# GNN layer kernel: in-degree embedding rows for the first 40 windows moved from gathers to one-hot matmuls, with re-cut edge segments and a re-tuned side-work schedule

A Trainium2 kernel in raw Bass, reviewed for correctness before it was run.

## The reference

~~~python
import numpy as np
import jax
import jax.numpy as jnp
def _softmax(x, axis=-1):
    return jax.nn.softmax(x, axis=axis)
def _gelu(x):
    return jax.nn.gelu(x, approximate=True)
def _silu(x):
    return jax.nn.silu(x)
def _sigmoid(x):
    return jax.nn.sigmoid(x)
def _layernorm(x, axis=-1, eps=1e-05):
    m = jnp.mean(x, axis=axis, keepdims=True)
    v = jnp.var(x, axis=axis, keepdims=True)
    return (x - m) / jnp.sqrt(v + eps)
def _scatter_add(tgt, idx, src, axis=0):
    return tgt.at[idx].add(src)
def _segment_sum(src, seg, n):
    return jax.ops.segment_sum(src, seg, n)
kernel_name = 'mk_gnn_preln_d1_gnn_r8_6732b0'
def setup_inputs(seed: int=0):
    np.random.seed(seed)
    _w = jnp.asarray
    def _rec_inputs():
        import jax
        import jax.numpy as jnp
        _gk = jax.random.key(seed)
        x = -0.0003713 + 1 * jax.random.normal(jax.random.fold_in(_gk, 1), (12500, 256), jnp.float32)
        _s = jax.random.randint(jax.random.fold_in(_gk, 2), (100000,), 0, 12500, jnp.int32)
        _d = jax.random.randint(jax.random.fold_in(_gk, 3), (100000,), 0, 12500, jnp.int32)
        _loop = jnp.arange(12500, dtype=jnp.int32)
        src = jnp.concatenate([_s, _d, _loop])
        dst = jnp.concatenate([_d, _s, _loop])
        _o = jnp.argsort(dst, stable=True)
        src = src[_o]
        dst = dst[_o]
        edge_attr_128 = 9.41057e-06 + 1 * jax.random.normal(jax.random.fold_in(_gk, 11), (212500, 128), jnp.float32)
        node_vec1 = jax.random.uniform(jax.random.fold_in(_gk, 13), (12500, 1), jnp.float32, 0.0, 0.999973)
        node_vec1_n2 = jax.random.uniform(jax.random.fold_in(_gk, 14), (12500, 1), jnp.float32, 0.0, 0.999973)
        return (x, src, dst, edge_attr_128, node_vec1, node_vec1_n2)
    x, src, dst, edge_attr_128, node_vec1, node_vec1_n2 = _rec_inputs()
    def _L0_gnn_setup():
        import jax, jax.numpy as jnp
        import numpy as np
        NUM_NODES = 6250
        NUM_EDGES = 200000
        NODE_DIM = 256
        EDGE_DIM = 128
        MAX_IN_DEGREE = 512
        MAX_OUT_DEGREE = 512
        key = jax.random.key(seed)
        ks = jax.random.split(key, 12)
        x = jax.random.normal(ks[0], (NUM_NODES, NODE_DIM), dtype=jnp.float32)
        edge_index = jax.random.randint(ks[1], (2, NUM_EDGES), 0, NUM_NODES, dtype=jnp.int64 if jax.config.read('jax_enable_x64') else jnp.int32)
        edge_attr = jax.random.normal(ks[2], (NUM_EDGES, EDGE_DIM), dtype=jnp.float32)
        voronoi_values = jax.random.uniform(ks[3], (NUM_NODES, 1), dtype=jnp.float32)
        centralities = jax.random.uniform(ks[4], (NUM_NODES, 1), dtype=jnp.float32)
        z_in = jax.random.normal(ks[5], (MAX_IN_DEGREE, NODE_DIM), dtype=jnp.float32)
        z_out = jax.random.normal(ks[6], (MAX_OUT_DEGREE, NODE_DIM), dtype=jnp.float32)
        W_cent = jax.random.normal(ks[7], (1, NODE_DIM), dtype=jnp.float32) * 0.5
        b_cent = jnp.zeros((NODE_DIM,), dtype=jnp.float32)
        W_vor = jax.random.normal(ks[8], (1, NODE_DIM), dtype=jnp.float32) * 0.5
        b_vor = jnp.zeros((NODE_DIM,), dtype=jnp.float32)
        W_sum = jax.random.normal(ks[9], (EDGE_DIM, NODE_DIM), dtype=jnp.float32) * (1.0 / np.sqrt(EDGE_DIM))
        b_sum = jnp.zeros((NODE_DIM,), dtype=jnp.float32)
        return {'x': x, 'edge_index': edge_index, 'edge_attr': edge_attr, 'voronoi_values': voronoi_values, 'centralities': centralities, 'z_in': z_in, 'z_out': z_out, 'W_cent': W_cent, 'b_cent': b_cent, 'W_vor': W_vor, 'b_vor': b_vor, 'W_sum': W_sum, 'b_sum': b_sum}
    _L0_gnn_all = _L0_gnn_setup()
    _L0_gnn_in = {k: v for k, v in _L0_gnn_all.items() if k in ('z_in', 'z_out', 'W_cent', 'b_cent', 'W_vor', 'b_vor', 'W_sum', 'b_sum')}
    del _L0_gnn_all
    return {'x': x, 'src': src, 'dst': dst, 'edge_attr_128': edge_attr_128, 'node_vec1': node_vec1, 'node_vec1_n2': node_vec1_n2, 'L0_gnn_z_in': _L0_gnn_in['z_in'], 'L0_gnn_z_out': _L0_gnn_in['z_out'], 'L0_gnn_W_cent': _L0_gnn_in['W_cent'], 'L0_gnn_b_cent': _L0_gnn_in['b_cent'], 'L0_gnn_W_vor': _L0_gnn_in['W_vor'], 'L0_gnn_b_vor': _L0_gnn_in['b_vor'], 'L0_gnn_W_sum': _L0_gnn_in['W_sum'], 'L0_gnn_b_sum': _L0_gnn_in['b_sum']}
def reference(x, src, dst, edge_attr_128, node_vec1, node_vec1_n2, L0_gnn_z_in, L0_gnn_z_out, L0_gnn_W_cent, L0_gnn_b_cent, L0_gnn_W_vor, L0_gnn_b_vor, L0_gnn_W_sum, L0_gnn_b_sum):
    import jax
    import jax.numpy as jnp
    def _L0_gnn_ref(x, edge_index, edge_attr, voronoi_values, centralities, z_in, z_out, W_cent, b_cent, W_vor, b_vor, W_sum, b_sum):
        import jax, jax.numpy as jnp
        import numpy as np
        NUM_NODES = 6250
        NUM_EDGES = 200000
        NODE_DIM = 256
        EDGE_DIM = 128
        MAX_IN_DEGREE = 512
        MAX_OUT_DEGREE = 512
        num_nodes = x.shape[0]
        src = edge_index[0]
        dst = edge_index[1]
        ones = jnp.ones_like(src, dtype=jnp.int32)
        in_deg = jnp.minimum(jax.ops.segment_sum(ones, dst, num_segments=num_nodes), MAX_IN_DEGREE - 1)
        out_deg = jnp.minimum(jax.ops.segment_sum(ones, src, num_segments=num_nodes), MAX_OUT_DEGREE - 1)
        edge_proj = edge_attr @ W_sum + b_sum
        sum3d = jax.ops.segment_sum(edge_proj, src, num_segments=num_nodes)
        cent_term = jax.nn.sigmoid(centralities @ W_cent + b_cent)
        vor_term = jax.nn.sigmoid(voronoi_values @ W_vor + b_vor)
        return x + z_in[in_deg] + z_out[out_deg] + cent_term + vor_term + sum3d
    edge_index = jnp.stack([src, dst])
    h = jnp.maximum(_layernorm(x, axis=-1), 0.0)
    x = x + _L0_gnn_ref(h, edge_index, edge_attr_128, node_vec1, node_vec1_n2, L0_gnn_z_in, L0_gnn_z_out, L0_gnn_W_cent, L0_gnn_b_cent, L0_gnn_W_vor, L0_gnn_b_vor, L0_gnn_W_sum, L0_gnn_b_sum)
    return x
_drawn_inputs = setup_inputs
def setup_inputs(seed=0):
    import zlib
    import numpy as np
    out = dict(_drawn_inputs(seed))
    spreads = {'L0_gnn_b_cent': (0.0, 2.0), 'L0_gnn_b_vor': (0.0, 2.0), 'L0_gnn_b_sum': (0.0, 0.1)}
    factors = {'node_vec1': 8.0, 'node_vec1_n2': 8.0, 'L0_gnn_W_cent': 4.116, 'L0_gnn_W_vor': 4.361}
    for name, (base, spread) in spreads.items():
        noise = np.random.default_rng([zlib.crc32(name.encode()), seed]).standard_normal(out[name].shape)
        drawn = base * np.exp(spread * noise) if base else spread * noise
        out[name] = jnp.asarray(drawn.astype(out[name].dtype))
    for name, factor in factors.items():
        out[name] = (out[name] * factor).astype(out[name].dtype)
    return out
~~~

## The kernel before

This version passed the check below.

Parts that the change does not touch are left out, as marked.

~~~python
from contextlib import ExitStack
import concourse.bass as bass
from concourse import mybir
ALU = mybir.AluOpType
AXIS = mybir.AxisListType
ACT = mybir.ActivationFunctionType
F32 = mybir.dt.float32
BF16 = mybir.dt.bfloat16
F16 = mybir.dt.float16
I32 = mybir.dt.int32
P = 128
TABLES = 0
QUAD = 4
LOAD_TILES = 5
EDGE_SLOTS = 6
NODE_P = 125
WIDE_P = 112
STORE_WINDOWS = 5
X_WINDOWS = 5
HEAD = 160
EPS = 1e-5
SEGMENT_QUADS = (40, 150, 105, 70, 51)
ROW_GROUPS = (2, 2, 2, 2, 2)
SORT_WINDOWS = 100
PIECE_SLOTS = 11
HOT_SLOTS = 6
PIECE_AHEAD = 3
PIECE_LAG = 5
PIECE_END = 6
ROWS_LOADED = 4
GROUPS_LOADED = 8
FOLD_LAG = 2
PIECE_BANKS = 3
GATHERS = 15
GUEST_GATHERS = 18
GUEST_LEAD = 12
INDEX_RING = 8
INDEX_FIRST = 2
HOT_RING = 3
COUNT_RING = 3
LOAD_AHEAD = 4
ROW_SLOTS = 55
REST_STORE = 6
REST_LOAD = 10
MARK = 2.0 ** 18
COUNT_LAG = 3
TURN_LAG = 4
PRODUCT_LAG = 5
BIAS_LAG = 5
ADD_LAG = 7
Z_LAG = 9
BACK = 28
BACK_LAG = 25
COUNTED = 2
BUDGET = 5.5
BACKLOG = 2.0
BASE = (0.8, 1.4, 2.5)
COST = {"keys": (8.0, 0.0, 0.0), "totals": (0.42, 0.43, 0.0), "starts": (2.0, 0.0, 0.0), "lists": (8.0, 2.0, 0.0),
        "hist": (0.85, 1.1, 0.0), "stats": (0.62, 0.0, 0.0), "degrees": (2.0, 0.0, 0.0), "indegrees": (0.3, 0.0, 0.0),
        "clear": (0.0, 0.0, 2.5), "node": (2.3, 0.0, 1.3), "piece2": (0.78, 0.75, 0.0)}
def gnn_kernel(nc, x, src, dst, edge, cent, vor, z_in, z_out, w_cent, b_cent, w_vor, b_vor, w_sum, b_sum,
               tables, out):
    N, D = x.shape
    E, F = edge.shape
    DEG = z_in.shape[0]
    KZ = DEG // P
    FULL = E // P
    REST = E - FULL * P
    NT = FULL + (REST > 0)
    NQ = -(-NT // QUAD)
    NW = N // NODE_P
    SW = SORT_WINDOWS
    LOC = NODE_P
    ROW, SUM, KEY = F + 2, F + 1, F + 1
    NTP = NQ * QUAD
    NLOAD = FULL // LOAD_TILES
# ... lines 77 to 79 left out
    NS = len(SEGMENT_QUADS)
    CLEARS = 5
    GUESTS = NW - ROW_SLOTS
    assert GUESTS <= ROW_SLOTS and GUESTS % X_WINDOWS == 0 and ROW_SLOTS % X_WINDOWS == 0 and X_WINDOWS == STORE_WINDOWS
    batches = ((0, GUESTS), (GUESTS, NW))
    REST_PARTS = GUESTS // X_WINDOWS
    X_ORDER = list(range(ROW_SLOTS // X_WINDOWS, NW // X_WINDOWS)) + list(range(REST_PARTS, ROW_SLOTS // X_WINDOWS)) + list(
# ... lines 87 to 96 left out
    GMAX = max(ROW_GROUPS)
    pieces = [edges_in[s] // rows_in[s] + SW for s in range(NS)]
    piece0 = [sum(pieces[:s]) for s in range(NS + 1)]
    CMAX = max(pieces)
    assert CMAX <= 512
    area = [nc.dram_tensor(f"sorted{s}", (edges_in[s] + rows_in[s], ROW), F32).ap() for s in range(NS)]
# ... lines 103 to 107 left out
    KEYS = len(key_chunks)
    SRC_KEYS = 3
    assert HEAD >= SEGMENT_QUADS[0] * QUAD
    side = [[] for _ in range(NQ)]
    todo = {"totals": [(segment_of(h), ("totals", h, 0)) for h in range(quad0[1], NQ)],
            "piece": [(s, ("piece", s, c)) for s in range(NS - 1) for c in range(pieces[s])],
            "hist": [(0, ("hist", n, 0)) for n in range(NQ)] + [(0, ("indegrees", 0, 0))],
            "node": [x for b, (j0, j1) in enumerate(batches) for x in [(0, ("degrees", b, 0))]
                     + [(0, ("node", j, (j > j0) + 2 * (j < j1))) for j in range(j0, j1 + 1)]],
            "stats": [(0, ("stats", j, 0)) for j in range(NW)]}
    KEYS1 = quad0[1] + KEYS - SRC_KEYS
    STATS0 = quad0[1] + 40
    backlog = [0.0, 0.0, 0.0]
    def cost(item):
        return COST[f"piece{ROW_GROUPS[item[1]]}" if item[0] == "piece" else item[0]]
    def put(q, item):
        side[q].append(item)
        for e in range(3):
            backlog[e] += cost(item)[e]
    put(8, ("lists", 0, 0))
    for i in range(CLEARS):
        put(2 + 4 * i, ("clear", i, 0))
    for i in range(1, SRC_KEYS):
        put(3 * i, ("keys", i, 0))
    for i in range(SRC_KEYS, KEYS):
        put(quad0[1] + i - SRC_KEYS, ("keys", i, 0))
    for s in range(1, NS):
        put(quad0[s] - 4, ("starts", s, 0))
        put(quad0[s] + PIECE_LAG + 1, ("lists", s, 0))
    backlog = [0.0, 0.0, 0.0]
    for q in range(2, NQ):
        s = segment_of(q)
        for e in range(3):
            backlog[e] = max(0.0, backlog[e] + BASE[e] - BUDGET)
        left = [x for x in todo["totals"] if x[0] == s + 1]
        if left and q >= quad0[s] + 10:
            for _ in range(min(-(-len(left) // max(1, quad0[s + 1] - 5 - q)), len(left))):
                put(q, todo["totals"].pop(0)[1])
        ready = max((o for o in range(NS - 1) if q >= quad0[o + 1] + PIECE_LAG), default=-1)
        left = [x for x in todo["piece"] if x[0] <= ready]
        if left:
            end = quad0[ready + 2] + PIECE_LAG if ready + 2 < NS else NQ + PIECE_END
            for _ in range(min(-(-len(left) // max(1, end - q)), len(left))):
                put(q, todo["piece"].pop(0)[1])
        for _ in range(2):
            j = NW - len(todo["stats"])
            if j < NW and q >= (STATS0 if j < GUESTS else max(x_quad[j // X_WINDOWS], STATS0) + 12):
                put(q, todo["stats"].pop(0)[1])
        for line in ("node", "hist"):
            while q >= KEYS1 and todo[line]:
                kind, b, part = todo[line][0][1]
                if kind == "degrees" and NW - len(todo["stats"]) < (GUESTS, NW)[b]:
                    break
                if max(backlog[e] + min(COST[kind][e], BUDGET) for e in range(3)) > BUDGET + BACKLOG:
                    break
                put(q, todo[line].pop(0)[1])
                if kind == "node" and part % 2 and b % X_WINDOWS == 0 and b <= GUESTS:
                    out_quad[b // X_WINDOWS - 1] = q + REST_STORE
                    x_quad[X_ORDER.index(b // X_WINDOWS - 1)] = q + REST_LOAD
                if kind in ("node", "degrees"):
                    break
    assert not todo["totals"] and not todo["stats"]
    after = [x[1] for kind in ("piece", "hist", "node") for x in todo[kind]]
    side_ahead = [side[q] for q in range(PIECE_AHEAD, NQ)]
    side_ahead = [sum(side[0:PIECE_AHEAD + 1], [])] + side_ahead[1:] + [after] + [[] for _ in range(PIECE_AHEAD - 1)]
    assert len(side_ahead) == NQ
    ahead = pieces[NS - 1] - SW
    tail_adds = sorted([(4 + w * (ahead + 20) // ROW_SLOTS if w < ROW_SLOTS
                         else ahead + BACK_LAG + (w - ROW_SLOTS) * (NW - BACK_LAG - 5) // GUESTS, "z_in", w) for w in range(NW)]
                       + [(ahead + BIAS_LAG + w, "bias", w) for w in range(NW)]
                       + [(ahead + ADD_LAG + w, "product", w) for w in range(NW)]
                       + [(ahead + Z_LAG + w, "z_out", w) for w in range(NW)])
    added = {(kind, w): n + 1 for n, (_, kind, w) in enumerate(tail_adds)}
    guests = [("z_in", w) for _, kind, w in tail_adds if kind == "z_in" and w >= ROW_SLOTS]
    others = [(kind, w) for _, kind, w in tail_adds if kind == "z_out" or kind == "z_in" and w < ROW_SLOTS]
    step_of = {(kind, w): at for at, kind, w in tail_adds}
    lead = {g: step_of[g] - ahead if n < GUEST_GATHERS else GUEST_LEAD for n, g in enumerate(guests)}
    z_order = sorted(guests + others, key=lambda g: (step_of[g] - lead.get(g, 0), g[0] == "z_out"))
    ring_of = {g: (ring, n, order_) for ring, order_ in enumerate((others, guests)) for n, g in enumerate(order_)}
    store_start = list(range(0, SW - STORE_WINDOWS + 1, STORE_WINDOWS)) + [SW - 2, SW]
    with ExitStack() as ctx:
        def sb(name, shape, dt=F32):
            return ctx.enter_context(nc.sbuf_tensor(name, shape, dt))
        def sem(name):
            return ctx.enter_context(nc.semaphore(name))
# ... lines 193 to 202 left out
        src_w = sb("src_w", [P, NTP], BF16)
        hot_dh = sb("hot_dh", [P, COUNT_RING, 2, LOC, 2], BF16)
        hot_dl = sb("hot_dl", [P, COUNT_RING, 2, NW, 2], BF16)
        dst_parts = sb("dst_parts", [P, 2, NTP], BF16)
        gate_normed = sb("gate_normed", [P, 6 * D])
        gate = gate_normed[:, 0:4 * D].rearrange("p (b n) -> p b n", b=2)
        normed = gate_normed[:, 4 * D:6 * D].rearrange("p (b n) -> p b n", b=2)
        hot_w = sb("hot_w", [P, HOT_RING, 2, SW, 2], BF16)
        hot_t = sb("hot_t", [P, COUNT_RING, 2, SW, 2], BF16)
        z_places = ([z_rows[:, i, :] for i in range(GATHERS)],
                    [area_[:, i * D:(i + 1) * D] for area_ in (dst_parts[:, :, :].rearrange("p k t -> p (k t)").bitcast(F32),
                                                               key_f, gate_normed) for i in range(GUEST_GATHERS // 3)])
        ident = sb("ident", [P, P])
        before_b = sb("before_b", [P, P], BF16)
        after_b = sb("after_b", [P, P], BF16)
        unmark_b = sb("unmark_b", [P, P], BF16)
        ones_b = sb("ones_b", [P, P], BF16)
        ones_f = sb("ones_f", [P, 1])
        mark_col = sb("mark_col", [P, 1])
# ... lines 222 to 253 left out
        bank = [ctx.enter_context(nc.psum_tensor(f"bank{i}", [P, 512], F32)) for i in range(8)]
        ps_rank = bank[0][:, 0:SW * QUAD]
        ps_total = bank[1]
        ps_piece = [bank[2], bank[3], bank[5]]
        iota_ps = bank[4][:, 0:LOC]
        iota_pair = bank[4][:, P:P + LOC].bitcast(BF16).rearrange("p (n t) -> p n t", t=2)
        ps_in_count = bank[6][0:LOC, 0:NW]
        ps_sumT = bank[0:2]
        ps_y = bank[6:8]
        ps_gate = bank[7][0:NODE_P, 0:2 * D]
        s_src_in = sem("s_src_in")
        s_dst_in = sem("s_dst_in")
        s_const_in = sem("s_const_in")
        s_fill_out = sem("s_fill_out")
        s_edge = [sem(f"s_edge{i}") for i in range(EDGE_SLOTS)]
        s_edge_last = sem("s_edge_last")
        s_x = [sem(f"s_x{i}") for i in range(NW // X_WINDOWS)]
        s_scatter = [sem(f"s_scatter{i}") for i in range(EDGE_SLOTS)]
        s_scatter_last = sem("s_scatter_last")
        s_piece_in = [sem(f"s_piece_in{i}") for i in range(PIECE_SLOTS)]
# ... lines 274 to 301 left out
        s_hot_n = sem("s_hot_n")
        s_piece = sem("s_piece")
        s_summed = sem("s_summed")
        s_hot = sem("s_hot")
        s_count = sem("s_count")
        s_mean = sem("s_mean")
        s_var = sem("s_var")
        s_root = sem("s_root")
        s_deg = sem("s_deg")
        s_in_deg = sem("s_in_deg")
        s_out_deg = sem("s_out_deg")
        s_pre = sem("s_pre")
        s_norm = sem("s_norm")
        s_gate = sem("s_gate")
        s_node = sem("s_node")
        s_y = sem("s_y")
        s_added = sem("s_added")
        def by_partition(ap):
            return ap.rearrange("(p w) d -> p w d", w=NW)
# ... lines 321 to 330 left out
        class Rows:
            def __init__(self, eng, engine, s):
                self.eng, self.engine, self.s, self.values = eng, engine, s, []
            def load(self, c):
                eng, s = self.eng, self.s
                n = piece0[s] + c
                if c == 0:
                    eng.wait_ge(s_fill_out, 16 * NS)
                    wait_scattered(eng, min(quad0[s + 1] * QUAD, NT))
                    eng.wait_ge(s_lists, s + 1)
                if c % ROWS_LOADED == 0:
# ... lines 342 to 351 left out
        def _(sp):
            sp.dma_start(src_i[:, 0:FULL], src[0:FULL * P].rearrange("(p t) -> p t", p=P)).then_inc(s_src_in, 16)
            def load_edges(g):
                if g >= EDGE_SLOTS:
# ... lines 356 to 361 left out
            for g in range(1, EDGE_SLOTS):
                load_edges(g)
            sp.wait_ge(s_cleared, 1)
            sp.dma_start(edge_last[0:REST, 0:F], edge[FULL * P:E, :]).then_inc(s_edge_last, 16)
            for s in range(NS):
                sp.dma_start(area[s][edges_in[s]:edges_in[s] + rows_in[s], :].rearrange("(p k) f -> p (k f)", p=P),
                             fill[:, 0:ROW_GROUPS[s] * ROW]).then_inc(s_fill_out, 16)
            for k, v in enumerate((cent, vor)):
                sp.dma_start(vec_cols[0:NODE_P, k, :], v.rearrange("(p w) o -> p (w o)", w=NW)).then_inc(s_const_in, 16)
            for k, v in enumerate((w_cent, w_vor, b_cent, b_vor, b_sum)):
                row = v if k < 2 else v.rearrange("(o d) -> o d", o=1)
                sp.dma_start(rows_b[:, k, :], row[0].partition_broadcast(P)).then_inc(s_const_in, 16)
            sp.dma_start(w_sb[:, :], w_sum).then_inc(s_const_in, 16)
            def x_windows(j):
                i = X_ORDER[j]
                w0, w1 = i * X_WINDOWS, (i + 1) * X_WINDOWS
                at = w0 % ROW_SLOTS
                if i < REST_PARTS:
                    sp.wait_ge(s_guest[i], 32)
                for p0, p1 in ((0, WIDE_P), (WIDE_P, NODE_P)):
                    sp.dma_start(base[p0:p1, at:at + X_WINDOWS, :], by_partition(x)[p0:p1, w0:w1, :]).then_inc(s_x[j], 16)
            def guests_out(i):
                w0 = ROW_SLOTS + i * X_WINDOWS
                sp.wait_ge(s_node, (i + 1) * X_WINDOWS)
                for p0, p1 in ((0, WIDE_P), (WIDE_P, NODE_P)):
                    sp.dma_start(by_partition(out)[p0:p1, w0:w0 + X_WINDOWS, :],
                                 base[p0:p1, i * X_WINDOWS:(i + 1) * X_WINDOWS, :]).then_inc(s_guest[i], 16)
            def guests_in(i):
                w0 = ROW_SLOTS + i * X_WINDOWS
                sp.wait_ge(s_out[i], 32)
                for p0, p1 in ((0, WIDE_P), (WIDE_P, NODE_P)):
                    sp.dma_start(base[p0:p1, i * X_WINDOWS:(i + 1) * X_WINDOWS, :],
                                 by_partition(out)[p0:p1, w0:w0 + X_WINDOWS, :]).then_inc(s_guest[i], 16)
            rows = [Rows(sp, mybir.EngineType.SP, s) for s in range(NS)]
            for q in range(NQ):
                for g in range(EDGE_SLOTS, NLOAD):
                    if -(-(g - EDGE_SLOTS + 1) * LOAD_TILES // QUAD) + LOAD_AHEAD == q:
                        load_edges(g)
                if q == x_quad[0]:
                    sp.wait_ge(s_keys, KEYS)
                for j, at in enumerate(x_quad):
                    if at == q:
                        x_windows(j)
                for i, at in enumerate(out_quad):
                    if at == q:
                        guests_out(i)
                for what, s, i in side_ahead[q]:
                    if what == "piece":
                        rows[s].load(i)
            for c in range(pieces[NS - 1]):
                rows[NS - 1].load(c)
                i, left = divmod(c - ahead - BACK, X_WINDOWS)
                if left == 0 and 0 <= i < REST_PARTS:
                    guests_in(i)
            for stored in s_out:
                sp.wait_ge(stored, 32)
            sp.wait_ge(s_out_late, 32 * (len(store_start) - 1 - REST_PARTS))
        @block.gpsimd
        def _(pool):
            g = nc.gpsimd
            g.iota(pid[:, :], pattern=[[0, 1]], base=0, channel_multiplier=1,
                   allow_small_or_imprecise_dtypes=True).then_inc(s_made, 1)
            g.iota(iota_n[:, :], pattern=[[1, P]], base=0, channel_multiplier=0,
                   allow_small_or_imprecise_dtypes=True).then_inc(s_made, 1)
            g.iota(iota_h[:, :, :], pattern=[[1, LOC], [0, 2]], base=0, channel_multiplier=0,
                   allow_small_or_imprecise_dtypes=True).then_inc(s_made, 1)
            g.iota(iota_c[:, :], pattern=[[1, CMAX]], base=0, channel_multiplier=0,
                   allow_small_or_imprecise_dtypes=True).then_inc(s_made, 1)
            for q in range(NQ):
                pool.wait_ge(s_index, q + 1)
                for t in tiles(q):
                    c = q * QUAD + t
                    index = pos_i[:, q % INDEX_RING, t:t + 1]
                    rows = area[segment_of(q)][:, :]
                    if c < FULL:
                        load, slot, at = c // LOAD_TILES, c // LOAD_TILES % EDGE_SLOTS, c % LOAD_TILES
                        if at == 0:
                            pool.wait_ge(s_row_key, load + 1)
                        g.indirect_dma_start(rows, bass.IndirectOffsetOnAxis(index, 0), edge_ring[:, slot, at, :],
                                             None).then_inc(s_scatter[slot], 16)
                    else:
                        pool.wait_ge(s_row_key, NLOAD + 1)
                        g.indirect_dma_start(rows, bass.IndirectOffsetOnAxis(index[0:REST, :], 0),
                                             edge_last[0:REST, :], None).then_inc(s_scatter_last, 16)
            pool.wait_ge(s_in_deg, 1)
            wait_scattered(pool, NT)
            pool.wait_ge(s_node, NW)
            for kind, w in z_order:
                ring, n, order_ = ring_of[kind, w]
                places, landed = z_places[ring], s_z_row[ring]
                table, index = {"z_in": (z_in, deg_i), "z_out": (z_out, out_i)}[kind]
                if kind == "z_out":
                    pool.wait_ge(s_out_deg, w // COUNTED + 1)
                if n >= len(places):
                    pool.wait_ge(s_added, added[order_[n - len(places)]])
                g.indirect_dma_start(places[n % len(places)][0:NODE_P, :], None, table[:, :],
                                     bass.IndirectOffsetOnAxis(index[0:NODE_P, w:w + 1], 0)
                                     ).then_inc(landed[n % len(places)], 16)
        @block.vector
        def _(dve):
# ... lines 462 to 476 left out
            v.memset(dst_parts[:, :, NT:NTP], -1.0)
            v.memset(src_w[:, NT:NTP], -1.0)
            v.memset(key_f[:, NT:NTP], 0.0)
            v.memset(mark_col[:, :], -MARK)
            v.memset(zero_col[:, :], 0.0)
            v.memset(ones_b[:, :], 1.0).then_inc(s_cleared, 1)
            link(v.memset(ones_f[:, :], 1.0))
            dve.wait_ge(s_made, 2)
            v.tensor_scalar(ident[:, :], iota_n[:, 0:P], pid[:, :], None, ALU.is_equal)
            v.tensor_scalar(unmark_b[:, :], iota_n[:, 0:P], pid[:, :], -MARK, ALU.is_equal, ALU.mult)
            v.tensor_scalar(after_b[:, :], iota_n[:, 0:P], pid[:, :], None, ALU.is_le)
            link(v.tensor_scalar(junk[:, :, :].rearrange("p t n -> p (t n)")[:, 0:P], iota_n[:, 0:P], pid[:, :], MARK,
                                 ALU.is_equal, ALU.mult))
            v.scalar_tensor_tensor(out=before_b[:, :], in0=iota_n[:, 0:P], scalar=pid[:, :],
                                   in1=junk[:, :, :].rearrange("p t n -> p (t n)")[:, 0:P],
                                   op0=ALU.is_gt, op1=ALU.add)
            v.tensor_copy(iota_ps, iota_n[:, 0:LOC])
            dve.wait_ge(s_made, 3)
            link(v.tensor_copy(bank[4][:, P:P + LOC], iota_h[:, :, :].rearrange("p n t -> p (n t)").bitcast(F32)))
            link(v.tensor_scalar(valid[:, 0:1], pid[:, :], float(REST), None, ALU.is_lt))
            link(v.tensor_scalar(valid[:, 1:2], valid[:, 0:1], -1.0, None, ALU.add))
            def keys(i):
                k, c0, c1 = key_chunks[i]
                whole = (src_i, dst_i)[k][:, c0:c1]
# ... lines 501 to 522 left out
            def hot_tiles(to, keys_, h, n):
                part = keys_[:, h * QUAD:(h + 1) * QUAD].rearrange("p (g t) -> p g t", g=2)
                return v.tensor_tensor(to, part.unsqueeze(2).to_broadcast([P, 2, n, 2]),
                                       iota_pair[:, 0:n, :].unsqueeze(1).to_broadcast([P, 2, n, 2]), ALU.is_equal)
            def totals(h):
                if h >= COUNT_RING:
                    dve.wait_ge(s_total, h - COUNT_RING + 1)
# ... lines 530 to 544 left out
            def make_lists(s):
                b = s % 2
                C = pieces[s]
# ... lines 548 to 569 left out
                at = slice(32 * b, 32 * b + 1)
                v.tensor_scalar(row_i[at, 0:C], row_f[at, 0:C], float(edges_in[s]), None, ALU.min).then_inc(s_first_taken, 1)
                dve.wait_ge(s_window_of, s + 1)
                v.tensor_scalar(row_i[64 + 32 * b:65 + 32 * b, 0:C], ps_total[64 + 32 * b:65 + 32 * b, 0:C], -1.0, None, ALU.add)
                v.tensor_scalar(wkey[:, b, 0:C], ps_total[:, 0:C], -1.0, 256.0, ALU.add, ALU.mult).then_inc(s_lists, 1)
                dve.wait_ge(s_lists, s + 1)
            def piece(s, c):
# ... lines 577 to 582 left out
                G = ROW_GROUPS[s]
                v.scalar_tensor_tensor(out=hot_n[:, n % HOT_SLOTS, 0:G, :],
                                       in0=iota_ps.unsqueeze(1).to_broadcast([P, G, LOC]),
                                       scalar=wkey[:, s % 2, c:c + 1],
                                       in1=piece_ring[:, n % PIECE_SLOTS, 0:G, KEY:ROW].to_broadcast([P, G, LOC]),
                                       op0=ALU.add, op1=ALU.is_equal).then_inc(s_hot_n, 1)
                if c >= FOLD_LAG:
                    fold(s, c - FOLD_LAG)
# ... lines 591 to 594 left out
            def fold(s, c):
# ... lines 596 to 604 left out
                to = acc[0:LOC, bass.ds(groups[c % GROUPS_LOADED], 1), :].rearrange("p o f -> p (o f)")
                v.tensor_tensor(to, ps_piece[n % PIECE_BANKS][0:LOC, 0:SUM], to, ALU.add).then_inc(s_summed, 1)
            def hist(h):
                b = h % COUNT_RING
                if h >= COUNT_RING:
                    dve.wait_ge(s_count, h - COUNT_RING + 1)
                hot_tiles(hot_dl[:, b, :, :, :], dst_parts[:, 1, :], h, NW)
                hot_tiles(hot_dh[:, b, :, :, :], dst_parts[:, 0, :], h, LOC).then_inc(s_hot, 1)
            def indegrees():
                dve.wait_ge(s_count, NQ)
                v.tensor_scalar(deg_i[0:LOC, :], ps_in_count, DEG - 1.0, None, ALU.min).then_inc(s_in_deg, 1)
            def stat(w):
                if w % X_WINDOWS == 0:
                    dve.wait_ge(s_x[w // X_WINDOWS], 32)
                if w >= 2:
                    dve.wait_ge(s_mean, w - 1)
                link(v.bn_stats(stats[0:NODE_P, w % 2, :], base[0:NODE_P, order[w] % ROW_SLOTS, :]))
                v.bn_aggr(meanvar[0:NODE_P, w, :], stats[0:NODE_P, w % 2, :]).then_inc(s_mean, 1)
                if w + 1 in (GUESTS, NW):
                    w0 = 0 if w < GUESTS else GUESTS
                    dve.wait_ge(s_mean, w + 1)
                    v.tensor_scalar(rstd[0:NODE_P, 0, w0:w + 1], meanvar[0:NODE_P, w0:w + 1, 1], EPS, None,
                                    ALU.add).then_inc(s_var, 1)
            def degrees(b):
                ws = slice(*batches[b])
                dve.wait_ge(s_root, b + 1)
# ... lines 631 to 634 left out
            def node_args(w):
                b = w % 2
                if w >= 2:
                    dve.wait_ge(s_node, w - 1)
                for k in range(2):
                    last = v.scalar_tensor_tensor(out=gate[0:NODE_P, b, k * D:(k + 1) * D], in0=rows_b[0:NODE_P, k, :],
                                                  scalar=vec_cols[0:NODE_P, k, order[w]:order[w] + 1], in1=rows_b[0:NODE_P, 2 + k, :],
                                                  op0=ALU.mult, op1=ALU.add)
                    if k == 0:
                        yield
                last.then_inc(s_pre, 1)
                yield
            def node_sum(w):
# ... lines 648 to 656 left out
                need(m)
                v.tensor_tensor(row, ps_gate[:, D:2 * D], row, ALU.add).then_inc(s_node, 1)
                yield
            def node(w, parts):
                works = ([node_args(w)] if parts >= 2 else []) + ([node_sum(w - 1)] if parts % 2 else [])
                while works:
                    works = [x for x in works if next(x, "done") != "done"]
            def count_out(i):
                w0, w1 = i * COUNTED, (i + 1) * COUNTED
                dve.wait_ge(s_summed, piece0[NS - 1] + ahead + w1)
                v.tensor_scalar(out_i[0:NODE_P, w0:w1], acc[0:NODE_P, w0:w1, F], DEG - 1.0, None,
                                ALU.min).then_inc(s_out_deg, 1)
            def add_to_row(kind, w):
                row = base[0:NODE_P, w % ROW_SLOTS, :]
                if w >= ROW_SLOTS:
                    dve.wait_ge(s_guest[(w - ROW_SLOTS) // X_WINDOWS], 64)
                before = [added[kind_, w] for kind_ in ("z_in", "bias", "product", "z_out") if added[kind_, w] < added[kind, w]]
                if before:
                    dve.wait_ge(s_added, max(before))
                if kind == "bias":
                    dve.wait_ge(s_summed, piece0[NS - 1] + ahead + w + 1)
                    last = v.scalar_tensor_tensor(out=row, in0=rows_b[0:NODE_P, 4, :], scalar=acc[0:NODE_P, w, F:SUM], in1=row,
                                                  op0=ALU.mult, op1=ALU.add)
                elif kind == "product":
                    dve.wait_ge(s_y, w + 1)
                    last = v.tensor_tensor(row, ps_y[w % 2][0:NODE_P, 0:D], row, ALU.add)
                else:
                    ring, n, _ = ring_of[kind, w]
                    places = z_places[ring]
                    dve.wait_ge(s_z_row[ring][n % len(places)], 16 * (n // len(places) + 1))
                    last = v.tensor_tensor(row, places[n % len(places)][0:NODE_P, :], row, ALU.add)
                last.then_inc(s_added, 1)
            def hot_rows(q):
                if q >= HOT_RING:
# ... lines 691 to 705 left out
            for q in range(NQ):
# ... lines 707 to 710 left out
                for what, s, i in side[q] + (after if q == NQ - 1 else []):
# ... lines 712 to 716 left out
                        starts(s)
                    elif what == "lists":
                        make_lists(s)
                    elif what == "hist":
                        hist(s)
                    elif what == "stats":
                        stat(s)
                    elif what == "degrees":
                        degrees(s)
                    elif what == "node":
                        node(s, i)
                    elif what == "indegrees":
                        indegrees()
                    elif what == "piece":
                        piece(s, i)
                if INDEX_FIRST <= q < NQ - 1:
                    index(q)
            dve.wait_ge(s_node, NW)
            for c in range(pieces[NS - 1] + Z_LAG):
                if c < pieces[NS - 1]:
                    piece(NS - 1, c)
                i, late = divmod(c - ahead - COUNT_LAG - COUNTED + 1, COUNTED)
                if late == 0 and 0 <= i < NW // COUNTED:
                    count_out(i)
                for at, kind, w in tail_adds:
                    if at == c:
                        add_to_row(kind, w)
        @block.scalar
        def _(act):
# ... lines 746 to 749 left out
            def positions(q):
# ... lines 751 to 755 left out
                for t in range(QUAD):
                    last = a.activation(junk[:, t, :], part[:, t // 2, :, t % 2], ACT.Relu, bias=mark_col[:, :],
                                        accum_out=pos_f[:, q % 4, t:t + 1])
                last.then_inc(s_pos, 1)
            def row_keys(g):
                act.wait_ge(s_keys, 1 if (g + 1) * LOAD_TILES <= HEAD else SRC_KEYS)
                act.wait_ge(s_edge[g % EDGE_SLOTS], 16 * (g // EDGE_SLOTS + 1))
                a.activation(edge_ring[:, g % EDGE_SLOTS, :, KEY], key_f[:, g * LOAD_TILES:(g + 1) * LOAD_TILES],
                             ACT.Copy).then_inc(s_row_key, 1)
            def copy_sum(n):
                act.wait_ge(s_sumT, n + 1)
                if n >= 2:
                    act.wait_ge(s_y, n - 1)
                a.activation(sumT[:, n % 2, :], ps_sumT[n % 2][:, 0:LOC], ACT.Copy).then_inc(s_sumT_sb, 1)
            def store(i):
                w0, w1 = store_start[i:i + 2]
                at = w0 % ROW_SLOTS
                act.wait_ge(s_added, max(added["z_out", w] for w in range(w0, w1)))
                for p0, p1 in ((0, WIDE_P), (WIDE_P, NODE_P)):
                    act.dma_start(by_partition(out)[p0:p1, w0:w1, :], base[p0:p1, at:at + w1 - w0, :]).then_inc(
                        s_out[i] if i < REST_PARTS else s_out_late, 16)
            row_keys(0)
# ... lines 778 to 816 left out
        def _(pe):
# ... lines 818 to 828 left out
            def make_lists(s):
                C = pieces[s]
                pe.wait_ge(s_list_row, s + 1)
                pe.wait_ge(s_snap, s + 1)
                t_.matmul(ps_total[0:SW, 0:1], lists[0:1, 2, :], ones_f[0:1, 0:1], start=True, stop=True)
                t_.matmul(ps_total[0:SW, 1:2], lists[0:1, 4, :], ones_f[0:1, 0:1], start=True,
                          stop=True).then_inc(s_list_col, 1)
                pe.wait_ge(s_step, s + 1)
                t_.matmul(ps_total[:, 0:C], cols[0:SW, 1:2].to_broadcast([SW, P]), step[0:SW, 0:C], start=True,
                          stop=True).then_inc(s_first_row, 1)
                pe.wait_ge(s_first_taken, s + 1)
                t_.matmul(ps_total[:, 0:C], ones_f[0:SW, 0:1].to_broadcast([SW, P]), step[0:SW, 0:C], start=True,
                          stop=True).then_inc(s_window_of, 1)
            def rank(q):
                s = segment_of(q)
                if q == quad0[s]:
                    pe.wait_ge(s_starts, s + 1)
                    t_.matmul(ps_rank, ident[:, :], start_of[:, s % 2, :].rearrange("p (w g t) -> p g w t", g=2, t=2),
                              start=True, stop=True)
                pe.wait_ge(s_hot_w, q + 1)
                hot = hot_w[:, q % HOT_RING, :, :, :].rearrange("p g w t -> p (g w t)")
                t_.matmul(ps_rank, before_b[:, :], hot, start=False, stop=True,
                          skip_group_check=True).then_inc(s_rank, 1)
            def rebase(q):
                pe.wait_ge(s_pos, q + 1)
                hot = hot_w[:, q % HOT_RING, :, :, :].rearrange("p g w t -> p (g w t)")
                t_.matmul(ps_rank, after_b[:, :], hot, start=False, stop=False, skip_group_check=True)
                t_.matmul(ps_rank, unmark_b[:, :], hot, start=False, stop=True, skip_group_check=True).then_inc(s_based, 1)
            def piece(s, c):
                n = piece0[s] + c
                pe.wait_ge(s_hot_n, n + 1)
                if n >= PIECE_BANKS:
                    pe.wait_ge(s_summed, n - PIECE_BANKS + 1)
                to = ps_piece[n % PIECE_BANKS][0:LOC, 0:SUM]
                for k in range(ROW_GROUPS[s]):
                    last = t_.matmul(to, hot_n[:, n % HOT_SLOTS, k, :], piece_ring[:, n % PIECE_SLOTS, k, 0:SUM], start=(k == 0),
                                     stop=(k == ROW_GROUPS[s] - 1))
                last.then_inc(s_piece, 1)
            def turn(w):
                pe.wait_ge(s_summed, piece0[NS - 1] + ahead + w + 1)
                if w >= 2:
                    pe.wait_ge(s_sumT_sb, w - 1)
                t_.matmul(ps_sumT[w % 2][:, 0:LOC], acc[0:NODE_P, w, 0:F], ident[0:NODE_P, 0:LOC],
                          start=True, stop=True).then_inc(s_sumT, 1)
            def product(n):
                if n == 0:
                    pe.wait_ge(s_in_deg, 1)
                    pe.wait_ge(s_node, NW)
                pe.wait_ge(s_sumT_sb, n + 1)
                if n >= 2:
                    pe.wait_ge(s_added, added["product", n - 2])
                t_.matmul(ps_y[n % 2][0:NODE_P, 0:D], sumT[:, n % 2, :], w_sb[:, :], start=True, stop=True).then_inc(s_y, 1)
            def count(h):
                b = h % COUNT_RING
                pe.wait_ge(s_hot, h + 1)
                for t in tiles(h):
                    last = t_.matmul(ps_in_count, hot_dh[:, b, t // 2, :, t % 2], hot_dl[:, b, t // 2, :, t % 2],
                                     start=(h == 0 and t == 0), stop=(h == NQ - 1 and t == len(tiles(h)) - 1))
                last.then_inc(s_count, 1)
            for h in range(quad0[1]):
                totals(h)
            for q in range(NQ):
                rank(q)
                for what, s, i in side[q] + (after if q == NQ - 1 else []):
                    if what == "totals":
                        totals(s)
                    elif what == "lists":
                        make_lists(s)
                    elif what == "hist":
                        count(s)
                    elif what == "piece":
                        piece(s, i)
                rebase(q)
            for c in range(pieces[NS - 1] + PRODUCT_LAG):
                if c < pieces[NS - 1]:
                    piece(NS - 1, c)
                if c >= ahead + PRODUCT_LAG:
                    product(c - ahead - PRODUCT_LAG)
                if ahead + TURN_LAG <= c < pieces[NS - 1] + TURN_LAG:
                    turn(c - ahead - TURN_LAG)
_INS = ['x', 'src', 'dst', 'edge_attr_128', 'node_vec1', 'node_vec1_n2', 'L0_gnn_z_in', 'L0_gnn_z_out',
        'L0_gnn_W_cent', 'L0_gnn_b_cent', 'L0_gnn_W_vor', 'L0_gnn_b_vor', 'L0_gnn_W_sum', 'L0_gnn_b_sum']
def kernel(**inputs):
# ... lines 912 to 917 left out
    for name in _INS:
        a = _np.ascontiguousarray(inputs[name])
        arrays[f"in_{name}_dram"] = a
        aps[name] = nc.dram_tensor(f"in_{name}_dram", a.shape, _mybir.dt.from_np(a.dtype), kind="ExternalInput").ap()
    n, d = inputs['x'].shape
    f = inputs['edge_attr_128'].shape[1]
    out = nc.dram_tensor("out_0_dram", (n, d), _mybir.dt.float32, kind="ExternalOutput").ap()
    tables = [nc.dram_tensor(f"table{t}", (n // NODE_P * P, f), _mybir.dt.float32).ap() for t in range(TABLES)]
# ... lines 926 to 931 left out
~~~

## The change

The tail of the kernel is bound by indirect gathers of z_in and z_out rows, so the z_in rows of the first 40 windows are produced on the tensor engine while edges are still being sorted. Once the in-degree histogram is finished, `dst_parts` is dead, and its bytes hold the z_in table and a one-hot matrix. A small fp16 matmul spreads a window's degrees over all partitions, a compare makes the one-hot, and four accumulating matmuls pick the rows. The first segment shrinks to 25 quads so that piece work starts earlier, and the histogram goes ahead of the node work so that the table can be loaded in time.

~~~diff
--- before.py
+++ after.py
@@ -16,11 +16,11 @@
 NODE_P = 125
 WIDE_P = 112
 STORE_WINDOWS = 5
 X_WINDOWS = 5
-HEAD = 160
+HEAD = 100
 EPS = 1e-5
-SEGMENT_QUADS = (40, 150, 105, 70, 51)
+SEGMENT_QUADS = (25, 160, 105, 75, 51)
 ROW_GROUPS = (2, 2, 2, 2, 2)
 SORT_WINDOWS = 100
 PIECE_SLOTS = 11
 HOT_SLOTS = 6
@@ -33,8 +33,11 @@
 PIECE_BANKS = 3
 GATHERS = 15
 GUEST_GATHERS = 18
 GUEST_LEAD = 12
+PICKED = 40
+TABLE_AT = 4
+PICK_AT = 10
 INDEX_RING = 8
 INDEX_FIRST = 2
 HOT_RING = 3
 COUNT_RING = 3
@@ -51,14 +54,14 @@
 Z_LAG = 9
 BACK = 28
 BACK_LAG = 25
 COUNTED = 2
-BUDGET = 5.5
+BUDGET = 5.3
 BACKLOG = 2.0
-BASE = (0.8, 1.4, 2.5)
-COST = {"keys": (8.0, 0.0, 0.0), "totals": (0.42, 0.43, 0.0), "starts": (2.0, 0.0, 0.0), "lists": (8.0, 2.0, 0.0),
-        "hist": (0.85, 1.1, 0.0), "stats": (0.62, 0.0, 0.0), "degrees": (2.0, 0.0, 0.0), "indegrees": (0.3, 0.0, 0.0),
-        "clear": (0.0, 0.0, 2.5), "node": (2.3, 0.0, 1.3), "piece2": (0.78, 0.75, 0.0)}
+BASE = (0.7, 1.2, 2.5)
+COST = {"keys": (8.0, 0.0, 0.0), "totals": (0.33, 0.35, 0.0), "starts": (2.0, 0.0, 0.0), "lists": (8.0, 2.0, 0.0),
+        "hist": (0.7, 1.0, 0.0), "stats": (0.62, 0.0, 0.0), "degrees": (2.0, 0.0, 0.0), "indegrees": (0.3, 0.0, 0.0),
+        "clear": (0.0, 0.0, 2.5), "node": (2.3, 0.0, 1.3), "piece2": (0.75, 0.66, 0.0), "pick": (1.1, 3.0, 0.0)}
 def gnn_kernel(nc, x, src, dst, edge, cent, vor, z_in, z_out, w_cent, b_cent, w_vor, b_vor, w_sum, b_sum,
                tables, out):
     N, D = x.shape
     E, F = edge.shape
@@ -113,9 +116,11 @@
             "piece": [(s, ("piece", s, c)) for s in range(NS - 1) for c in range(pieces[s])],
             "hist": [(0, ("hist", n, 0)) for n in range(NQ)] + [(0, ("indegrees", 0, 0))],
             "node": [x for b, (j0, j1) in enumerate(batches) for x in [(0, ("degrees", b, 0))]
                      + [(0, ("node", j, (j > j0) + 2 * (j < j1))) for j in range(j0, j1 + 1)]],
-            "stats": [(0, ("stats", j, 0)) for j in range(NW)]}
+            "stats": [(0, ("stats", j, 0)) for j in range(NW)],
+            "pick": [(0, ("pick", w, 0)) for w in range(PICKED + 1)]}
+    hist_end = NQ
     KEYS1 = quad0[1] + KEYS - SRC_KEYS
     STATS0 = quad0[1] + 40
     backlog = [0.0, 0.0, 0.0]
     def cost(item):
@@ -123,13 +128,13 @@
     def put(q, item):
         side[q].append(item)
         for e in range(3):
             backlog[e] += cost(item)[e]
-    put(8, ("lists", 0, 0))
+    put(4, ("lists", 0, 0))
     for i in range(CLEARS):
         put(2 + 4 * i, ("clear", i, 0))
     for i in range(1, SRC_KEYS):
-        put(3 * i, ("keys", i, 0))
+        put(3 * i - 1, ("keys", i, 0))
     for i in range(SRC_KEYS, KEYS):
         put(quad0[1] + i - SRC_KEYS, ("keys", i, 0))
     for s in range(1, NS):
         put(quad0[s] - 4, ("starts", s, 0))
@@ -139,10 +144,10 @@
         s = segment_of(q)
         for e in range(3):
             backlog[e] = max(0.0, backlog[e] + BASE[e] - BUDGET)
         left = [x for x in todo["totals"] if x[0] == s + 1]
-        if left and q >= quad0[s] + 10:
-            for _ in range(min(-(-len(left) // max(1, quad0[s + 1] - 5 - q)), len(left))):
+        if left and q >= quad0[s] + (6 if s == 0 else 10):
+            for _ in range(min(-(-len(left) // max(1, quad0[s + 1] - 4 - q)), len(left))):
                 put(q, todo["totals"].pop(0)[1])
         ready = max((o for o in range(NS - 1) if q >= quad0[o + 1] + PIECE_LAG), default=-1)
         left = [x for x in todo["piece"] if x[0] <= ready]
         if left:
@@ -152,29 +157,33 @@
         for _ in range(2):
             j = NW - len(todo["stats"])
             if j < NW and q >= (STATS0 if j < GUESTS else max(x_quad[j // X_WINDOWS], STATS0) + 12):
                 put(q, todo["stats"].pop(0)[1])
-        for line in ("node", "hist"):
+        if not todo["hist"] and hist_end == NQ:
+            hist_end = q
+        for line in ("hist", "node", "pick"):
             while q >= KEYS1 and todo[line]:
                 kind, b, part = todo[line][0][1]
+                if kind == "pick" and (todo["node"] or q < hist_end + PICK_AT):
+                    break
                 if kind == "degrees" and NW - len(todo["stats"]) < (GUESTS, NW)[b]:
                     break
                 if max(backlog[e] + min(COST[kind][e], BUDGET) for e in range(3)) > BUDGET + BACKLOG:
                     break
                 put(q, todo[line].pop(0)[1])
                 if kind == "node" and part % 2 and b % X_WINDOWS == 0 and b <= GUESTS:
                     out_quad[b // X_WINDOWS - 1] = q + REST_STORE
                     x_quad[X_ORDER.index(b // X_WINDOWS - 1)] = q + REST_LOAD
-                if kind in ("node", "degrees"):
+                if kind in ("node", "degrees", "pick"):
                     break
     assert not todo["totals"] and not todo["stats"]
-    after = [x[1] for kind in ("piece", "hist", "node") for x in todo[kind]]
+    after = [x[1] for kind in ("piece", "hist", "node", "pick") for x in todo[kind]]
     side_ahead = [side[q] for q in range(PIECE_AHEAD, NQ)]
     side_ahead = [sum(side[0:PIECE_AHEAD + 1], [])] + side_ahead[1:] + [after] + [[] for _ in range(PIECE_AHEAD - 1)]
     assert len(side_ahead) == NQ
     ahead = pieces[NS - 1] - SW
-    tail_adds = sorted([(4 + w * (ahead + 20) // ROW_SLOTS if w < ROW_SLOTS
-                         else ahead + BACK_LAG + (w - ROW_SLOTS) * (NW - BACK_LAG - 5) // GUESTS, "z_in", w) for w in range(NW)]
+    tail_adds = sorted([(4 + (w - PICKED) * (ahead + 20) // (ROW_SLOTS - PICKED) if w < ROW_SLOTS
+                         else ahead + BACK_LAG + (w - ROW_SLOTS) * (NW - BACK_LAG - 5) // GUESTS, "z_in", w) for w in range(PICKED, NW)]
                        + [(ahead + BIAS_LAG + w, "bias", w) for w in range(NW)]
                        + [(ahead + ADD_LAG + w, "product", w) for w in range(NW)]
                        + [(ahead + Z_LAG + w, "z_out", w) for w in range(NW)])
     added = {(kind, w): n + 1 for n, (_, kind, w) in enumerate(tail_adds)}
@@ -208,8 +217,15 @@
         gate = gate_normed[:, 0:4 * D].rearrange("p (b n) -> p b n", b=2)
         normed = gate_normed[:, 4 * D:6 * D].rearrange("p (b n) -> p b n", b=2)
         hot_w = sb("hot_w", [P, HOT_RING, 2, SW, 2], BF16)
         hot_t = sb("hot_t", [P, COUNT_RING, 2, SW, 2], BF16)
+        z_area = dst_parts[:, :, :].rearrange("p k t -> p (k t)").bitcast(F32)
+        z_table = z_area[:, 0:KZ * D].rearrange("p (c d) -> p c d", c=KZ)
+        z_hot = z_area[:, KZ * D:KZ * D + KZ * NODE_P].rearrange("p (c n) -> p c n", c=KZ)
+        assert KZ * (D + NODE_P) <= NTP
+        ident_h = sb("ident_h", [P, P], F16)
+        deg_h = sb("deg_h", [P, NW], F16)
+        bins = sb("bins", [P, KZ])
         z_places = ([z_rows[:, i, :] for i in range(GATHERS)],
                     [area_[:, i * D:(i + 1) * D] for area_ in (dst_parts[:, :, :].rearrange("p k t -> p (k t)").bitcast(F32),
                                                                key_f, gate_normed) for i in range(GUEST_GATHERS // 3)])
         ident = sb("ident", [P, P])
@@ -260,8 +276,10 @@
         ps_in_count = bank[6][0:LOC, 0:NW]
         ps_sumT = bank[0:2]
         ps_y = bank[6:8]
         ps_gate = bank[7][0:NODE_P, 0:2 * D]
+        ps_spread = bank[6][:, 0:NODE_P]
+        ps_pick = bank[7][0:NODE_P, 0:D]
         s_src_in = sem("s_src_in")
         s_dst_in = sem("s_dst_in")
         s_const_in = sem("s_const_in")
         s_fill_out = sem("s_fill_out")
@@ -307,8 +325,13 @@
         s_mean = sem("s_mean")
         s_var = sem("s_var")
         s_root = sem("s_root")
         s_deg = sem("s_deg")
+        s_z_table = sem("s_z_table")
+        s_spread = sem("s_spread")
+        s_pick_hot = sem("s_pick_hot")
+        s_pick = sem("s_pick")
+        s_pick_added = sem("s_pick_added")
         s_in_deg = sem("s_in_deg")
         s_out_deg = sem("s_out_deg")
         s_pre = sem("s_pre")
         s_norm = sem("s_norm")
@@ -404,8 +427,11 @@
                         x_windows(j)
                 for i, at in enumerate(out_quad):
                     if at == q:
                         guests_out(i)
+                if q == min(hist_end + TABLE_AT, NQ - 1):
+                    sp.wait_ge(s_in_deg, 1)
+                    sp.dma_start(z_table, z_in.rearrange("(c p) d -> p c d", p=P)).then_inc(s_z_table, 16)
                 for what, s, i in side_ahead[q]:
                     if what == "piece":
                         rows[s].load(i)
             for c in range(pieces[NS - 1]):
@@ -445,8 +471,9 @@
                                              edge_last[0:REST, :], None).then_inc(s_scatter_last, 16)
             pool.wait_ge(s_in_deg, 1)
             wait_scattered(pool, NT)
             pool.wait_ge(s_node, NW)
+            pool.wait_ge(s_pick_added, PICKED)
             for kind, w in z_order:
                 ring, n, order_ = ring_of[kind, w]
                 places, landed = z_places[ring], s_z_row[ring]
                 table, index = {"z_in": (z_in, deg_i), "z_out": (z_out, out_i)}[kind]
@@ -482,8 +509,11 @@
             v.memset(ones_b[:, :], 1.0).then_inc(s_cleared, 1)
             link(v.memset(ones_f[:, :], 1.0))
             dve.wait_ge(s_made, 2)
             v.tensor_scalar(ident[:, :], iota_n[:, 0:P], pid[:, :], None, ALU.is_equal)
+            v.tensor_scalar(ident_h[:, :], iota_n[:, 0:P], pid[:, :], None, ALU.is_equal)
+            for c in range(KZ):
+                v.tensor_scalar(bins[:, c:c + 1], pid[:, :], float(c * P), None, ALU.add)
             v.tensor_scalar(unmark_b[:, :], iota_n[:, 0:P], pid[:, :], -MARK, ALU.is_equal, ALU.mult)
             v.tensor_scalar(after_b[:, :], iota_n[:, 0:P], pid[:, :], None, ALU.is_le)
             link(v.tensor_scalar(junk[:, :, :].rearrange("p t n -> p (t n)")[:, 0:P], iota_n[:, 0:P], pid[:, :], MARK,
                                  ALU.is_equal, ALU.mult))
@@ -611,9 +641,19 @@
                 hot_tiles(hot_dl[:, b, :, :, :], dst_parts[:, 1, :], h, NW)
                 hot_tiles(hot_dh[:, b, :, :, :], dst_parts[:, 0, :], h, LOC).then_inc(s_hot, 1)
             def indegrees():
                 dve.wait_ge(s_count, NQ)
-                v.tensor_scalar(deg_i[0:LOC, :], ps_in_count, DEG - 1.0, None, ALU.min).then_inc(s_in_deg, 1)
+                v.tensor_scalar(deg_i[0:LOC, :], ps_in_count, DEG - 1.0, None, ALU.min)
+                v.tensor_scalar(deg_h[0:LOC, :], ps_in_count, DEG - 1.0, None, ALU.min).then_inc(s_in_deg, 1)
+            def pick(w):
+                if w > 0:
+                    dve.wait_ge(s_pick, w)
+                    row = base[0:NODE_P, w - 1, :]
+                    v.tensor_tensor(row, ps_pick, row, ALU.add).then_inc(s_pick_added, 1)
+                if w < PICKED:
+                    dve.wait_ge(s_spread, w + 1)
+                    v.tensor_tensor(z_hot, ps_spread.unsqueeze(1).to_broadcast([P, KZ, NODE_P]),
+                                    bins[:, :].unsqueeze(2).to_broadcast([P, KZ, NODE_P]), ALU.is_equal).then_inc(s_pick_hot, 1)
             def stat(w):
                 if w % X_WINDOWS == 0:
                     dve.wait_ge(s_x[w // X_WINDOWS], 32)
                 if w >= 2:
@@ -669,9 +709,10 @@
             def add_to_row(kind, w):
                 row = base[0:NODE_P, w % ROW_SLOTS, :]
                 if w >= ROW_SLOTS:
                     dve.wait_ge(s_guest[(w - ROW_SLOTS) // X_WINDOWS], 64)
-                before = [added[kind_, w] for kind_ in ("z_in", "bias", "product", "z_out") if added[kind_, w] < added[kind, w]]
+                before = [at for kind_ in ("z_in", "bias", "product", "z_out") for at in [added.get((kind_, w), NQ)]
+                          if at < added[kind, w]]
                 if before:
                     dve.wait_ge(s_added, max(before))
                 if kind == "bias":
                     dve.wait_ge(s_summed, piece0[NS - 1] + ahead + w + 1)
@@ -722,8 +763,12 @@
                     elif what == "stats":
                         stat(s)
                     elif what == "degrees":
                         degrees(s)
+                    elif what == "pick":
+                        if s == 0:
+                            dve.wait_ge(s_node, NW)
+                        pick(s)
                     elif what == "node":
                         node(s, i)
                     elif what == "indegrees":
                         indegrees()
@@ -731,8 +776,9 @@
                         piece(s, i)
                 if INDEX_FIRST <= q < NQ - 1:
                     index(q)
             dve.wait_ge(s_node, NW)
+            dve.wait_ge(s_pick_added, PICKED)
             for c in range(pieces[NS - 1] + Z_LAG):
                 if c < pieces[NS - 1]:
                     piece(NS - 1, c)
                 i, late = divmod(c - ahead - COUNT_LAG - COUNTED + 1, COUNTED)
@@ -871,14 +917,30 @@
                 t_.matmul(ps_sumT[w % 2][:, 0:LOC], acc[0:NODE_P, w, 0:F], ident[0:NODE_P, 0:LOC],
                           start=True, stop=True).then_inc(s_sumT, 1)
             def product(n):
                 if n == 0:
-                    pe.wait_ge(s_in_deg, 1)
-                    pe.wait_ge(s_node, NW)
+                    pe.wait_ge(s_pick_added, PICKED)
                 pe.wait_ge(s_sumT_sb, n + 1)
                 if n >= 2:
                     pe.wait_ge(s_added, added["product", n - 2])
                 t_.matmul(ps_y[n % 2][0:NODE_P, 0:D], sumT[:, n % 2, :], w_sb[:, :], start=True, stop=True).then_inc(s_y, 1)
+            def spread(w):
+                t_.matmul(ps_spread, deg_h[0:NODE_P, w:w + 1].to_broadcast([NODE_P, P]), ident_h[0:NODE_P, 0:NODE_P],
+                          start=True, stop=True).then_inc(s_spread, 1)
+            def pick(w):
+                if w == 0:
+                    pe.wait_ge(s_in_deg, 1)
+                    pe.wait_ge(s_node, NW)
+                    pe.wait_ge(s_z_table, 16)
+                    spread(0)
+                if w < PICKED:
+                    pe.wait_ge(s_pick_hot, w + 1)
+                    pe.wait_ge(s_pick_added, w)
+                    for c in range(KZ):
+                        last = t_.matmul(ps_pick, z_hot[:, c, :], z_table[:, c, :], start=(c == 0), stop=(c == KZ - 1))
+                    last.then_inc(s_pick, 1)
+                    if w + 1 < PICKED:
+                        spread(w + 1)
             def count(h):
                 b = h % COUNT_RING
                 pe.wait_ge(s_hot, h + 1)
                 for t in tiles(h):
@@ -895,8 +957,10 @@
                     elif what == "lists":
                         make_lists(s)
                     elif what == "hist":
                         count(s)
+                    elif what == "pick":
+                        pick(s)
                     elif what == "piece":
                         piece(s, i)
                 rebase(q)
             for c in range(pieces[NS - 1] + PRODUCT_LAG):
~~~

## The check

The check is the build for the chip, then a run in the instruction-level simulator with its race detector on. The run must end, and the outputs must be finite and agree with the reference within bounds. The ways it can end:

A. it passes
B. a data race: two accesses to the same memory (SBUF, PSUM or DRAM) that nothing orders, a PSUM bank conflict among them
C. a semaphore race: a wait that different increments can meet, or an increment or clear that is not ordered with a wait and can change what the wait sees
D. deadlock or hang: instructions wait on each other for ever, whether the build finds the cycle, the simulator stops, or the run times out
E. NaN or inf turns up in an output or on the way
F. wrong values: finite, but they differ from the reference by more than the check allows
G. a read of memory that was never written or still holds another tile's data, or an access out of bounds
H. the build refuses the kernel: no space, an operand or instruction that the hardware rules do not allow, or a check of the builder such as low-precision accumulation
I. the chip stops the program with an error

## The review, before the run

Sizes: NT = 1661, NQ = 416, NW = 100, KZ = 4, ROW_SLOTS = 55, GUESTS = 45.

**Reuse of `dst_parts`.** The table takes fp32 columns 0..1023 and `z_hot` takes 1024..1523. The area has 1664, and the assert needs 1524.
- The last readers are the `hist` instructions. SP loads the table only after `sp.wait_ge(s_in_deg, 1)`, and that increment sits on the second `indegrees` instruction, behind `dve.wait_ge(s_count, NQ)`.
- Guest gathers overwrite the area only after `pool.wait_ge(s_pick_added, PICKED)`, which follows the last pick matmul through `s_pick`.

**Pick handshake.** Items run w = 0..40.
- PE `pick(0)` issues `spread(0)` before it waits on `s_pick_hot`, so DVE's wait for `s_spread` 1 is met.
- `spread(w+1)` follows `s_pick_hot` w+1, so bank 6 has been read before it is rewritten.
- DVE rewrites `z_hot` in item w+1 only after `s_pick` w+1.
- Bank 7 is rewritten only after `s_pick_added` reaches w.
- While DVE reads bank 7, PE's pick code may write only bank 6, so there is no bank conflict.
- Item 40 only adds row 39. Totals are 40 for `s_spread`, `s_pick_hot`, `s_pick` and `s_pick_added`, and each has a single producing engine.

**Banks 6 and 7 against other users.** `ps_in_count` is closed and read before `s_in_deg`. `ps_gate` is finished by `s_node` = NW. PE waits for both in `pick(0)`. `product(0)` now waits for `s_pick_added` 40, which implies both.

**Base rows.** Items are placed only when `todo["node"]` is empty, and DVE waits `s_node` NW at item 0. Slots 0..39 then hold windows 0..39. The tail starts behind `dve.wait_ge(s_pick_added, PICKED)`, so the bias add on those rows is ordered after the pick add.

**Missing keys in `added`.** The tail has 60 + 300 = 360 entries. The default NQ = 416 is larger than any real value, so an absent z_in is dropped from `before`.

**Tail order.** Both rings keep DVE's order. z_in 40..54 fall at steps 4, 12, ..., 116. A later guest reuses a place 18 guests back, about 28 steps, against a lead of 12. The wait on an earlier add is therefore not circular.

**SP stall.** SP waits for `s_in_deg` at iteration `hist_end + 4`, while `indegrees` sits in quad `hist_end - 1`. By then SP has issued edges about three quads past its own index and pieces two quads ahead. DVE can reach `indegrees` without anything later from SP. PE needs the table from `hist_end + 10` on.

**Segments.**
- 25 + 160 + 105 + 75 + 51 = 416, and HEAD = 100 = 25·4.
- Boundaries at 100, 740, 1160 and 1460 tiles are all multiples of 5, so `wait_scattered` still ends on whole loads.
- Pieces are 150, 420, 310, 250 and 200, so CMAX = 420 ≤ 512. `ahead` stays 100.
- Segment 1 totals run in quads 6..20, after `lists` 0 at quad 4 and before `starts` 1 at quad 21.
- Segment 0 pieces end before `lists` 2 reuses their buffers at quad 191.
- Positions stay below 81920 plus padding, well under MARK = 262144.

**Numerics and layout.** Degrees are at most 511, exact in fp16. `(c p) d -> p c d` matches `bins` = pid + 128c. The window index of `deg_h` is the one `deg_i` uses. `deg_h` is written and read on 125 partitions, and `bins` and `z_hot` on 128.

**Least trust.** SBUF space deserves it: three new tensors need about 0.5 KB, and the wider CMAX buffers add several hundred bytes to an already crowded layout whose full list is not shown. Second is the earlier start of totals after `keys`. The waits in `make_lists(0)` at quad 4 lie between `keys(1)` at quad 2 and the first totals at quad 6. No broken ordering was found.

A 0.81, B 0.05, C 0.01, D 0.04, E 0.01, F 0.02, G 0.01, H 0.04, I 0.01

Forecast: A

## The result

The version passed the check. It also gave the right result on a Trainium2 chip.

## Which parts matter

Each of these was run through the same check:

- the change without its part at lines 735 to 899 (from `for c in range(pieces[NS - 1] + Z_LAG):`) of the kernel before: deadlocked ("DeadlockException: Deadlock detected! / simulate(): machine quiescent with 6 timeline(s) still parked — deadlock: /   core 0 I-15844: parked on SemWait { wait: SyncWait { sync_type: semaphore, id: 223, ant_name: Some("s_index"), wait_mode: sem_ge_imm, wait_value: Some(290), wait_reg: None }, receive_overhead_ns: 8 }")

## Why

The pass rests on a closed handshake between PE and VectorE, and on placement of the new work. Each slip below is not run unless marked.

**The handshake.** PE's `pick(0)` issues `spread(0)` before it reaches `pe.wait_ge(s_pick_hot, w + 1)`. VectorE's `dve.wait_ge(s_spread, w + 1)` is therefore met without needing VectorE's pick work first; the waits ahead of it in `pick(0)` are for `s_in_deg`, `s_node` and SP's `s_z_table`. `spread(w + 1)` follows the wait for `s_pick_hot` at w+1, so bank 6 has been read. VectorE rewrites `z_hot` only after `dve.wait_ge(s_pick, w)`, and PE rewrites bank 7 only after `pe.wait_ge(s_pick_added, w)`. While VectorE adds from bank 7, the pick code lets PE write bank 6 but not bank 7. Items 0 to 40 give 40 increments on each of the four semaphores. Issuing `spread(0)` after the `s_pick_hot` wait would leave each engine waiting for the other.

**The run with a part left out.** The cut spans the new VectorE wait before the tail, PE's `spread` and `pick`, their dispatch and the new wait in `product`.
- In code order, Pool's loop opens each trip with `pool.wait_ge(s_index, q + 1)`; a value of 290 is its trip q = 289.
- VectorE's loop handles the items of `side[q]` before `index(q)`, and its `pick(0)` waits for `s_spread` at 1.
- With no `spread` on PE, that count stays 0. VectorE cannot go on to the indices, and Pool waits for VectorE.

The tool text shows one wait out of six parked timelines, on `s_index`, which in the printed code is Pool's, so VectorE as holder is read from the code. On that reading the value also shows that picks begin well before quad 416, so the fallback `NQ - 1` for the table load was not used.

**The table's bytes.** `dst_parts` is last read by `hist`. SP loads over it after `sp.wait_ge(s_in_deg, 1)`, and that increment follows `dve.wait_ge(s_count, NQ)`. SP reaches this wait at iteration `hist_end + 4`, with pieces issued through `side[hist_end + 6]`, while `indegrees` sits in `side[hist_end - 1]`. With `TABLE_AT = -4`, SP would have issued pieces only through `side[hist_end - 2]`. Any piece in the `indegrees` quad would then close a cycle.

**Base rows.** Rows below 40 no longer have a z_in entry in `added`, so `before` cannot order their first tail add. `dve.wait_ge(s_pick_added, PICKED)` does that instead. The default `NQ` = 416 exceeds the 360 tail entries and drops out. Plain indexing would raise a KeyError while the kernel is being built.

**Values.** `(c p) d -> p c d` places row p + 128c where `bins` expects it. With `(p c)`, degree 17 would fetch row 68. Degrees up to 511 are exact in fp16. Bf16 would round odd degrees above 256, but 212500 edges over 12500 nodes average 17, so this check might not show that slip.

**Not settled.** No run removed one wait alone. Some may be redundant: when picks finish inside the quad loop, VectorE's later indices already put Pool's last scatters behind them, which may cover `pool.wait_ge(s_pick_added, PICKED)`. `product(0)` depends on tail folds that come after VectorE's own wait. The cut run kept Pool's wait and stopped before `product(0)`. The bodies of `index` and `starts`, most of `keys`, and the full SBUF list are left out above. For those, only the pass itself speaks.

## On a chip

A chip run is shown and gave the right result, so what stays open is other timings and other data. The Trainium skill's PSUM page says engines that overlap on one bank and quadrant raise an error instead of stalling; by the code, banks 6 and 7 are kept apart by semaphores and not by timing. Nothing shown says how many chip runs were made or whether any degree was large.

## The review in hindsight

The forecast was right. The deciding step was "PE `pick(0)` issues `spread(0)` before it waits on `s_pick_hot`", together with the count of 40 on all four semaphores. The run without PE's part agrees: VectorE's wait for `s_spread` has no other source.

The SP stall was worked out in the right terms, how far SP has issued against the quad that holds `indegrees`. That is a place where a different constant could make a cycle.

For the earlier totals the review cites "`keys(1)` at quad 2 and the first totals at quad 6". Segment 1 starts at tile 100, past `HEAD`, and `put(3 * i - 1, ("keys", i, 0))` also puts `keys(2)` at quad 5, one quad before the totals. The chunk bounds are left out above.

Placing the least trust in SBUF space was reasonable, since the full list of tensors is not printed. The pass closed it.

## What to carry to other kernels

When work moves onto two engines that take turns, find the first issue that needs nothing from the other side's half of the exchange, and check that every engine has its half. Here VectorE's half without PE's stopped the whole pipeline, and the wait in the tool text is, by the code, that of a third engine downstream. When a queue that also feeds the main loop gains a wait, count how far it has issued by then against the item that releases it. When an add leaves an ordering table, look for the wait that replaces it: the Trainium skill's VectorE page says that program order alone does not make a same-engine read after write safe.
